# A change to a kernel

A Trainium2 kernel in raw Bass. Each change is traced through the code before it is run; then its result is given, and at the end why.

## The inputs

From the reference program:

~~~python
kernel_name = 'mk_xattn_seq_d2_seqx_r4_96f1b7'
~~~

The reference program's inputs, by name, type and shape:

~~~text
x: float32 [8, 256, 256]
ctx_1024: float32 [8, 256, 256]
L0_xattn_mmha_wq: float32 [256, 256]
L0_xattn_mmha_wq_b: float32 [256]
L0_xattn_mmha_wk: float32 [256, 256]
L0_xattn_mmha_wk_b: float32 [256]
L0_xattn_mmha_wv: float32 [256, 256]
L0_xattn_mmha_wv_b: float32 [256]
L0_xattn_mmha_wo: float32 [256, 256]
L0_xattn_mmha_wo_b: float32 [256]
L0_xattn_mha_wq: float32 [256, 256]
L0_xattn_mha_wq_b: float32 [256]
L0_xattn_mha_wk: float32 [256, 256]
L0_xattn_mha_wk_b: float32 [256]
L0_xattn_mha_wv: float32 [256, 256]
L0_xattn_mha_wv_b: float32 [256]
L0_xattn_mha_wo: float32 [256, 256]
L0_xattn_mha_wo_b: float32 [256]
L0_xattn_ln1_g: float32 [256]
L0_xattn_ln1_b: float32 [256]
L0_xattn_ln2_g: float32 [256]
L0_xattn_ln2_b: float32 [256]
L0_xattn_ln3_g: float32 [256]
L0_xattn_ln3_b: float32 [256]
L0_xattn_ffn_w1: float32 [256, 1024]
L0_xattn_ffn_b1: float32 [1024]
L0_xattn_ffn_w2: float32 [1024, 256]
L0_xattn_ffn_b2: float32 [256]
L1_xattn_sa_wq: float32 [256, 256]
L1_xattn_sa_bq: float32 [256]
L1_xattn_sa_wk: float32 [256, 256]
L1_xattn_sa_bk: float32 [256]
L1_xattn_sa_wv: float32 [256, 256]
L1_xattn_sa_bv: float32 [256]
L1_xattn_sa_wo: float32 [256, 256]
L1_xattn_sa_bo: float32 [256]
L1_xattn_ca_wq: float32 [256, 256]
L1_xattn_ca_bq: float32 [256]
L1_xattn_ca_wk: float32 [256, 256]
L1_xattn_ca_bk: float32 [256]
L1_xattn_ca_wv: float32 [256, 256]
L1_xattn_ca_bv: float32 [256]
L1_xattn_ca_wo: float32 [256, 256]
L1_xattn_ca_bo: float32 [256]
L1_xattn_ln1_g: float32 [256]
L1_xattn_ln1_b: float32 [256]
L1_xattn_ln2_g: float32 [256]
L1_xattn_ln2_b: float32 [256]
L1_xattn_ln3_g: float32 [256]
L1_xattn_ln3_b: float32 [256]
L1_xattn_router_w: float32 [256, 8]
L1_xattn_router_b: float32 [8]
L1_xattn_e_w1: float32 [8, 256, 1024]
L1_xattn_e_b1: float32 [8, 1024]
L1_xattn_e_w2: float32 [8, 1024, 256]
L1_xattn_e_b2: float32 [8, 256]
~~~

## The kernel

This version passes the check below. Parts that the changes do not touch are left out, as marked.

~~~python
from contextlib import ExitStack
import numpy as np
import concourse.bass as bass
from concourse import mybir
F32 = mybir.dt.float32
F32R = mybir.dt.float32r
BF16 = mybir.dt.bfloat16
U32 = mybir.dt.uint32
I32 = mybir.dt.int32
ALU = mybir.AluOpType
ACT = mybir.ActivationFunctionType
AX_X = mybir.AxisListType.X
P = 128
B, S, D = 8, 256, 256
H, DK = 16, 16
FF, E = 1024, 8
TILES = S // P
KC = D // P
FC = FF // P
HPC = H // KC
LANES = 4
TURNS = B // LANES
CALLS = 4
NCALL = CALLS * LANES
ALL_TILES = B * TILES
EPS = 1e-5
SCALE = DK ** -0.5
MASKED = -1e30
GROUP = 256
GT = GROUP // P
TOP = 2
REGION = 2 * B * S
EXPERT_TILES = REGION // GROUP
SLOT_TILES = (TOP * B * S + E * (GROUP - 1)) // GROUP
assert SLOT_TILES % 2 == 1
PAIRS = SLOT_TILES // 2
PLACES = SLOT_TILES + 2
X_TILES = E * EXPERT_TILES + 1
WRITTEN_AT_FIRST = 16
FFN, FINAL = "ffn", "final"
LAG = {"scalar": {"ctx": 0, "T": 0.0, "q": 1.3, "k": 0, "v": 1.0, "out_T": 0.5, "up": 0.7, "head": 0.3, "shift": 0.5, "final_T": 0.5},
# ... lines 42 to 44 left out
MAX_PACE = 0.75
CAUSAL = (True, False, True, False)
# ... lines 47 to 87 left out
STEPS = sorted((step for s in range(NCALL + 3) for step in plan_slot(s)), key=lambda step: step[0])
def count_steps():
    place, total = {}, {}
    for _, kind, lane, arg in STEPS:
        place[kind, lane, arg] = total.get(kind, 0)
        total[kind] = total.get(kind, 0) + 1
    return place, total
PLACE, TOTAL = count_steps()
WORK_BANKS = 2
FREE_AT_FIRST = 1
USES = {"ctx": 1, "T": 1, "q": 1, "k": 1, "v": 1, "shift": 1, "turn": 2, "out_T": 1, "wo": 1, "up": 1, "down": 1, "final_T": 1, "router": 1, "rank": 1}
def count_work():
    uses, n = {}, 0
    for _, kind, lane, arg in STEPS:
        for j in range(USES.get(kind, 0)):
            uses[kind, lane, arg, j] = (n, n % WORK_BANKS, n // WORK_BANKS)
            n += 1
    return uses, n, [len(range(b, n, WORK_BANKS)) for b in range(WORK_BANKS)]
WORK, WORK_TOTAL, WORK_PER_BANK = count_work()
def build(nc, t, out):
    with ExitStack() as ctx:
        def sb(name, shape, dt=F32):
            return ctx.enter_context(nc.sbuf_tensor(name, shape, dt))
        x_rows = nc.dram_tensor("x_rows", [B, S, D], F32).ap()
        slots_x = nc.dram_tensor("slots_x", [X_TILES * GROUP, D], F32).ap()
        ident = sb("ident", [P, P])
        minus_half = sb("minus_half", [P, TILES])
        eps = sb("eps", [P, TILES])
        top = sb("top", [P, ALL_TILES, E])
        slot_of = sb("slot_of", [P, TOP, ALL_TILES], U32)
        next_slot = sb("next_slot", [P, E])
        zeros = sb("zeros", [P, S])
        attention_part(nc, t, x_rows, slots_x, zeros, ident, minus_half, eps, top, slot_of, next_slot)
        moe_part(nc, t, out, x_rows, slots_x, zeros, ident, minus_half, top, slot_of, next_slot)
def attention_part(nc, t, x_rows, slots_x, zeros, ident, minus_half, eps, top, slot_of, next_slot):
    with ExitStack() as ctx:
        def sb(name, shape, dt=F32):
            return ctx.enter_context(nc.sbuf_tensor(name, shape, dt))
        def ring(n, name, shape, dt=F32):
            return [sb(f"{name}{i}", shape, dt) for i in range(n)]
        def psum(name):
            return ctx.enter_context(nc.psum_tensor(name, [P, 512], F32))
        def sem(name):
            return ctx.enter_context(nc.semaphore(name))
        wq = [sb(f"wq{c}", [P, KC, D]) for c in range(CALLS)]
        wk = [sb(f"wk{c}", [P, KC, D]) for c in range(CALLS)]
        wv = [sb(f"wv{c}", [P, KC, D]) for c in range(CALLS)]
        wo = [sb(f"wo{c}", [P, KC, D]) for c in range(CALLS)]
        w1 = sb("w1", [P, KC, FF])
        w2 = sb("w2", [P, FC, D])
        bq = sb("bq", [P, CALLS, KC])
        bk = sb("bk", [P, CALLS, KC])
        b1 = sb("b1", [P, FC])
        bv = sb("bv", [P, CALLS, KC])
        bo = sb("bo", [P, CALLS, D])
        b2 = sb("b2", [P, D])
        pre = {0: "L0_xattn_ln1", 1: "L0_xattn_ln2", FFN: "L0_xattn_ln3"}
        pre_gain = {k: sb(f"pre_gain_{k}", [P, KC]) for k in pre}
        pre_shift = {k: sb(f"pre_shift_{k}", [P, KC]) for k in pre}
        post = {3: "L1_xattn_ln1", FINAL: "L1_xattn_ln2"}
        gain = {k: sb(f"gain_{k}", [P, D]) for k in post}
        shift = {k: sb(f"shift_{k}", [P, D]) for k in post}
        ident_b = sb("ident_b", [P, P], BF16)
        mask_qk = sb("mask_qk", [P, P], BF16)
        x = ring(LANES, "x", [P, TILES, D])
        cT = ring(LANES, "cT", [P, KC, S])
        q_stack = ring(3, "q_stack", [P, HPC, S], F32R)
        k_stack = ring(3, "k_stack", [P, HPC, S], F32R)
        v = ring(3, "v", [P, TILES, H, 2 * DK])
        ctx_in = ring(2, "ctx_in", [P, TILES, D])
        h = ring(2, "h", [P, TILES, D])
        hT = ring(2, "hT", [P, KC, S])
        u = ring(2, "u", [P, H // 4, S])
        q_hi, q_lo, k_hi, k_lo = (sb(n, [P, KC, S], F32R) for n in ("q_hi", "q_lo", "k_hi", "k_lo"))
        router_w = sb("router_w", [P, KC, E])
        router_b = sb("router_b", [P, E])
        iota_e = sb("router_iota", [P, E])
        before = sb("before", [P, P], BF16)
        ones = sb("ones", [P, P], BF16)
        logits = sb("logits", [P, TILES, E])
        ordered = sb("ordered", [P, TILES, E])
        index = sb("index", [P, TILES, E], U32)
        index_f = sb("index_f", [P, TILES, TOP])
        chosen = [sb(f"chosen{i}", [P, TILES, E]) for i in range(TOP)]
        both = sb("both", [P, TILES * E], BF16)
        slot_e = sb("slot_e", [P, TILES, E])
        slot_chosen = [sb(f"slot_chosen{i}", [P, TILES, E]) for i in range(TOP)]
        slot_f = sb("slot_f", [P, TOP, TILES])
        slots = [sb(f"slots{i}", [P, TOP, TILES], U32) for i in range(LANES)]
        neg_max = sb("neg_max", [P, TILES, H])
        neg_max_T = sb("neg_max_T", [H, S], F32R)
        probs = ring(8, "probs", [P, TILES * S])
        inv_sum = sb("inv_sum", [P, TILES, H])
        o = sb("o", [P, TILES, D])
        oT = sb("oT", [P, KC, S])
        hidden = sb("hidden", [P, FC, S])
        stats = sb("stats", [P, TILES, 6])
        mean_var = sb("mean_var", [P, TILES, 2])
        var_eps = sb("var_eps", [P, TILES])
        rstd = sb("rstd", [P, TILES])
# ... lines 188 to 216 left out
        shift_T_ready = sem("shift_T_ready")
        shift_stacked = [sem(f"shift_stacked{i}") for i in range(3)]
        s1_full = sem("s1_full")
        s1_free = [sem(f"s1_free{i}") for i in range(2)]
# ... lines 221 to 234 left out
        zeroed = sem("zeroed")
        gate = sem("scatter_gate")
        masked = sem("masked")
        stored = sem("stored")
        def nth(it, kind, lane, arg):
            return it * TOTAL[kind] + PLACE[kind, lane, arg] + 1
        def filled(it, kind, lane, arg, j=0):
            return it * WORK_TOTAL + WORK[kind, lane, arg, j][0] + 1
        def bank(kind, lane, arg, j=0):
            return work[WORK[kind, lane, arg, j][1]]
        def freed(kind, lane, arg, j=0):
            return work_free[WORK[kind, lane, arg, j][1]]
        def bank_uses(it, kind, lane, arg, j=0):
            _, b, k = WORK[kind, lane, arg, j]
            return it * WORK_PER_BANK[b] + k + FREE_AT_FIRST
        def call(it, n):
            return it * NCALL + n
        def run(it, step, lag):
            own = [(at + lag.get(kind, 0), kind, lane, arg) for at, kind, lane, arg in STEPS if kind in step]
            for _, kind, lane, arg in sorted(own, key=lambda one: one[0]):
                step[kind](it, lane, arg)
        def exps_done(it, n, hd):
            return call(it, n) * H + hd + 1 + len(s2)
        def buffer_uses(it, n):
            return it * len(range(n % 3, NCALL, 3)) + n // 3 + 1
        STACK_LOADS = 13
        SCATTER = 16 * TOP * TILES
        layers = ["L0_xattn_mmha_w{}", "L0_xattn_mha_w{}", "L1_xattn_sa_w{}", "L1_xattn_ca_w{}"]
        biases = ["L0_xattn_mmha_w{}_b", "L0_xattn_mha_w{}_b", "L1_xattn_sa_b{}", "L1_xattn_ca_b{}"]
        CALL_ROWS = 2 * KC + 2
        FIRST_ROWS = CALL_ROWS + 2
        REST_ROWS = (CALLS - 1) * CALL_ROWS + 2 + 2 * (len(pre) - 1) + 2 * len(post) + 2
        def load_biases(engine, c, done):
            with nc.allow_non_contiguous_dma(reason="biases, one for each partition"):
                for dst, key in ((bq, "q"), (bk, "k")):
                    for half in range(KC):
                        src = t[biases[c].format(key)].rearrange("(c i d) -> c d i", c=KC, d=DK)[half]
                        engine.dma_start(dst[:, c, half:half + 1], src.rearrange("d (i a) -> d i a", a=1)).then_inc(done, 16)
                engine.dma_start(bv[:, c, :], t[biases[c].format("v")].rearrange("(k p) -> p k", p=P)).then_inc(done, 16)
            engine.dma_start(bo[:, c, :], t[biases[c].format("o")].partition_broadcast(P)).then_inc(done, 16)
        def load_pre(engine, k, done):
            with nc.allow_non_contiguous_dma(reason="gains and shifts, one for each partition"):
                engine.dma_start(pre_gain[k][:], t[pre[k] + "_g"].rearrange("(k p) -> p k", p=P)).then_inc(done, 16)
                engine.dma_start(pre_shift[k][:], t[pre[k] + "_b"].rearrange("(k p) -> p k", p=P)).then_inc(done, 16)
        block = ctx.enter_context(nc.Block())
        @block.sync
        def _(sp):
            def rows_of(src, it, lane):
                return src.rearrange("b (t p) d -> p (b t) d", p=P)[:, bass.ds((it * LANES + lane) * TILES, TILES), :]
            def load_x(it, lane):
                sp.dma_start(x[lane][:], rows_of(t["x"], it, lane)).then_inc(x_in[lane], 16)
            def load_context(it, lane):
                sp.dma_start(ctx_in[lane % 2][:], rows_of(t["ctx_1024"], it, lane)).then_inc(ctx_loaded[lane % 2], 16)
            load_x(0, 0)
            for c in range(CALLS):
                for w, key in ((raw_q, "q"), (raw_k, "k")):
                    sp.dma_start(w[c][:], t[layers[c].format(key)].rearrange("(k p) n -> p k n", p=P)).then_inc(loaded_qk[c], 16)
                if c == 0:
                    load_context(0, 0)
            for c in range(CALLS):
                for w, key in ((wv, "v"), (wo, "o")):
                    sp.dma_start(w[c][:], t[layers[c].format(key)].rearrange("(k p) n -> p k n", p=P)).then_inc(loaded_vo[c], 16)
                if c == 0:
                    load_x(0, 1)
                    load_context(0, 1)
            for w, name in ((w1, "L0_xattn_ffn_w1"), (w2, "L0_xattn_ffn_w2")):
                sp.dma_start(w[:], t[name].rearrange("(k p) n -> p k n", p=P)).then_inc(loaded_ffn, 16)
            for k in (1, FFN):
                load_pre(sp, k, loaded_rest)
            for c in range(1, CALLS):
                load_biases(sp, c, loaded_rest)
            for k, name in post.items():
                sp.dma_start(gain[k][:], t[name + "_g"].partition_broadcast(P)).then_inc(loaded_rest, 16)
                sp.dma_start(shift[k][:], t[name + "_b"].partition_broadcast(P)).then_inc(loaded_rest, 16)
            with nc.allow_non_contiguous_dma(reason="1024 biases"):
                sp.dma_start(b1[:], t["L0_xattn_ffn_b1"].rearrange("(f p) -> p f", p=P)).then_inc(loaded_rest, 16)
            sp.dma_start(b2[:], t["L0_xattn_ffn_b2"].partition_broadcast(P)).then_inc(loaded_rest, 16)
            sp.dma_start(router_w[:], t["L1_xattn_router_w"].rearrange("(k p) n -> p k n", p=P)).then_inc(loaded_rest, 16)
            sp.dma_start(router_b[:], t["L1_xattn_router_b"].partition_broadcast(P)).then_inc(loaded_rest, 16)
            sp.wait_ge(consts, 1)
            sp.dma_start(slots_x[E * REGION:E * REGION + GROUP, :].rearrange("(g p) d -> p g d", p=P), zeros[:].unsqueeze(1).to_broadcast([P, GT, D])).then_inc(zeroed, 16)
            def stack_q(it, lane, c):
                buf = (c * LANES + lane) % 3
                sp.wait_ge(q_hi_ready, nth(it, "q", lane, c))
                for half in range(KC):
                    for row in (0, 2 * DK):
                        at = half * 64 + row
                        sp.dma_start(q_stack[buf][at:at + DK].bitcast(F32), q_hi[:, half, :].bitcast(F32)).then_inc(stacked[buf], 16)
                rows = q_stack[buf][3 * DK:3 * DK + 65:64].bitcast(F32)
                sp.dma_start(rows, zeros[0:2].unsqueeze(1).to_broadcast([2, HPC, S])).then_inc(stacked[buf], 16)
                sp.wait_ge(q_lo_ready, nth(it, "q", lane, c))
                for half in range(KC):
                    at = half * 64 + DK
                    sp.dma_start(q_stack[buf][at:at + DK].bitcast(F32), q_lo[:, half, :].bitcast(F32)).then_inc(stacked[buf], 16)
            def stack_k(it, lane, c):
                buf = (c * LANES + lane) % 3
                sp.wait_ge(k_hi_ready, nth(it, "k", lane, c))
                for half in range(KC):
                    for row in (0, DK):
                        at = half * 64 + row
                        sp.dma_start(k_stack[buf][at:at + DK].bitcast(F32), k_hi[:, half, :].bitcast(F32)).then_inc(stacked[buf], 16)
                sp.wait_ge(k_lo_ready, nth(it, "k", lane, c))
                for half in range(KC):
                    at = half * 64 + 2 * DK
                    sp.dma_start(k_stack[buf][at:at + DK].bitcast(F32), k_lo[:, half, :].bitcast(F32)).then_inc(stacked[buf], 16)
            def stack_shift(it, lane, c):
                sp.wait_ge(shift_T_ready, nth(it, "shift", lane, c))
                buf = (c * LANES + lane) % 3
                rows = q_stack[buf][3 * DK:3 * DK + 65:64].bitcast(F32)
                sp.dma_start(rows, neg_max_T[:].bitcast(F32)).then_inc(shift_stacked[buf], 16)
            def next_context(it, lane, _):
                sp.wait_ge(ctx_T_ready, nth(it, "ctx", lane, 0))
                if lane < 2:
                    load_context(it, lane + 2)
                else:
                    load_context((it + 1) % TURNS, lane - 2)
            def store(it, lane, _):
                sp.wait_ge(work_full, filled(it, "final_T", lane, FINAL))
                sp.dma_start(rows_of(x_rows, it, lane), x[lane][:]).then_inc(stored, 16)
            def load(it, lane, when):
                if when == "late":
                    sp.wait_ge(x_free[lane - 2], it + FREE_AT_FIRST)
                    load_x(it, lane)
                else:
                    sp.wait_ge(scattered[lane], SCATTER * (it + 1))
                    load_x((it + 1) % TURNS, lane)
            with sp.Fori(0, TURNS) as it:
                run(it, {"ctx": next_context, "q": stack_q, "k": stack_k, "shift": stack_shift, "store": store, "load": load}, LAG["sync"])
            sp.wait_ge(zeroed, 16)
            sp.wait_ge(stored, 16 * B)
            for lane in (0, 1):
                sp.wait_ge(x_in[lane], 16 * (TURNS + 1))
            for lane in range(LANES):
                sp.wait_ge(scattered[lane], SCATTER * TURNS)
            for i in range(2):
                sp.wait_ge(ctx_loaded[i], 16 * (2 * TURNS + 1))
        @block.gpsimd
        def _(pool):
            pool.memset(ident[:], 0.0)
            pool.memset(minus_half[:], -0.5)
            pool.memset(eps[:], EPS)
            pool.memset(mask_qk[:], 0.0)
            pool.memset(ident_b[:], 0.0)
            pool.memset(zeros[:], 0.0)
            pool.memset(ones[:], 1.0)
            pool.iota(iota_e[:], pattern=[[1, E]], base=0, channel_multiplier=0, allow_small_or_imprecise_dtypes=True)
            pool.iota(next_slot[:], pattern=[[REGION, E]], base=0, channel_multiplier=0, allow_small_or_imprecise_dtypes=True)
            for buf in v:
                pool.memset(buf[:], 1.0)
            pool.memset(k_stack[2][:].bitcast(F32), 1.0)
            pool.memset(q_stack[2][:].bitcast(F32), 0.0)
            pool.drain()
            for m in (ident, ident_b):
                pool.affine_select(out=m[:], in_=m[:], compare_op=ALU.not_equal, fill=1.0, base=0, pattern=[[-1, P]], channel_multiplier=1)
            pool.affine_select(out=before[:], in_=ones[:], compare_op=ALU.is_gt, fill=0.0, base=0, pattern=[[1, P]], channel_multiplier=-1)
            pool.affine_select(out=mask_qk[:], in_=mask_qk[:], compare_op=ALU.is_ge, fill=MASKED, base=0, pattern=[[-1, P]], channel_multiplier=1)
            pool.drain()
            pool.sem_inc(consts, 1)
            def inverse_root(it, lane, stage):
                pool.wait_ge(var_ready, nth(it, "ln", lane, stage))
                pool.tensor_tensor(var_eps[:], mean_var[:, :, 1], eps[:], ALU.add)
                pool.drain()
                pool.tensor_tensor(rstd[:], var_eps[:], minus_half[:], ALU.pow).then_inc(rstd_ready, 1)
            pool.wait_ge(loaded_rows, 16 * FIRST_ROWS)
            def add_bias(it, lane, stage):
                if stage == 1 and lane == 0:
                    pool.wait_ge(loaded_rest, 16 * REST_ROWS)
                pool.wait_ge(work_full, filled(it, "T", lane, stage))
                row = b2[:] if stage == FFN else bo[:, stage, :]
                pool.tensor_tensor(x[lane][:], x[lane][:], row.unsqueeze(1).to_broadcast([P, TILES, D]), ALU.add).then_inc(x_biased, 1)
            def mask(it, lane, arg):
                c, hd = arg
                pool.wait_ge(probs_ready, exps_done(it, c * LANES + lane, hd))
                pool.sem_inc(gate, 1)
                blocks = probs[hd % 8][:].rearrange("p (k s) -> p k s", k=TILES)[:, :, 0:P]
                pool.affine_select(out=blocks, in_=blocks, compare_op=ALU.is_ge, fill=0.0, base=0, pattern=[[0, TILES], [1, P]], channel_multiplier=-1).then_inc(masked, 1)
            def scatter(it, lane, stage):
                pool.wait_ge(slots_ready, nth(it, "rank", lane, stage))
                pool.sem_inc(gate, 1)
                for i in range(TILES):
                    for j in range(TOP):
                        pool.indirect_dma_start(slots_x, bass.IndirectOffsetOnAxis(ap=slots[lane][:, j, i:i + 1], axis=0), x[lane][:, i, :], None).then_inc(scattered[lane], 16)
            def free_x(it, lane, _):
                pool.wait_ge(scattered[lane], SCATTER * (it + 1))
                pool.sem_inc(x_free[lane - 2], 1)
            with pool.Fori(0, TURNS) as it:
                run(it, {"ln": inverse_root, "T": add_bias, "mask": mask, "scatter": scatter, "free": free_x}, LAG["gpsimd"])
        @block.tensor
        def _(pe):
            for free in (*x_free, *work_free, *s1_free, *u_ready, *weighed):
                pe.sem_inc(free, FREE_AT_FIRST)
            pe.sem_inc(probs_ready, len(s2))
            pe.wait_ge(consts, 1)
            def take(it, kind, lane, arg, j=0):
                pe.wait_ge(freed(kind, lane, arg, j), bank_uses(it, kind, lane, arg, j))
                return bank(kind, lane, arg, j)
            def transpose_rows(dst, src):
                for k in range(KC):
                    for i in range(TILES):
                        last = pe.transpose(dst[:, k * S + i * P:k * S + (i + 1) * P], src[:, i, k * P:(k + 1) * P], ident[:])
                return last
            def ctx_T(it, lane, _):
                pe.wait_ge(ctx_loaded[lane % 2], 16 * (it * 2 + lane // 2 + 1))
                transpose_rows(take(it, "ctx", lane, 0), ctx_in[lane % 2]).then_inc(work_full, 1)
            def rows_T(it, lane, stage):
                if stage == 2:
                    pe.wait_ge(x_ready, it * (TOTAL["wo"] + TOTAL["down"]) + X_PLACE["down", lane, FFN] + 1)
                    src = x[lane]
                else:
                    pe.wait_ge(h_ready, nth(it, "ln", lane, stage))
                    src = x[lane] if stage == 3 else h[lane % 2]
                transpose_rows(take(it, "T", lane, stage), src).then_inc(work_full, 1)
            def project(it, kind, lane, c, w, src):
                dst = take(it, kind, lane, c)
                for half in range(KC):
                    for k in range(KC):
                        last = pe.matmul(dst[:, half * S:(half + 1) * S], w[c][:, k, half * P:(half + 1) * P], src[:, k, :], start=(k == 0), stop=(k == KC - 1))
                last.then_inc(work_full, 1)
            def project_q(it, lane, c):
                pe.wait_ge(reordered, c + 1)
                pe.wait_ge(hT_ready, nth(it, "T", lane, c))
                project(it, "q", lane, c, wq, hT[lane % 2])
            def project_k(it, lane, c):
                if not CAUSAL[c]:
                    pe.wait_ge(ctx_T_ready, nth(it, "ctx", lane, 0))
                project(it, "k", lane, c, wk, hT[lane % 2] if CAUSAL[c] else cT[lane])
            def project_rows(it, kind, lane, arg, w, src, chunks):
                dst = take(it, kind, lane, arg)
                for i in range(TILES):
                    for k in range(chunks):
                        last = pe.matmul(dst[:, i * D:(i + 1) * D], src[:, k, i * P:(i + 1) * P], w[:, k, :], start=(k == 0), stop=(k == chunks - 1))
                last.then_inc(work_full, 1)
            def project_v(it, lane, c):
                if lane == 0:
                    pe.wait_ge(loaded_vo[c], 16 * 2)
                project_rows(it, "v", lane, c, wv[c], hT[lane % 2] if CAUSAL[c] else cT[lane], KC)
            def scores_for_max(it, lane, arg):
                c, hd = arg
                n = c * LANES + lane
                if hd == 0:
                    pe.wait_ge(stacked[n % 3], 16 * STACK_LOADS * buffer_uses(it, n))
                pe.wait_ge(s1_free[hd % 2], call(it, n) * (H // 2) + hd // 2 + FREE_AT_FIRST)
                i, r = hd % HPC, 64 * (hd // HPC)
                dst = s1[hd % 2]
                for qt in range(TILES):
                    keys = (qt + 1) * P if CAUSAL[c] else S
                    last = pe.matmul(dst[:, qt * S:qt * S + keys], q_stack[n % 3][r:r + 4 * DK, i, qt * P:(qt + 1) * P],
                                     k_stack[n % 3][r:r + 4 * DK, i, 0:keys], start=True, stop=not CAUSAL[c])
                    if CAUSAL[c]:
                        last = pe.matmul(dst[:, qt * S + qt * P:qt * S + keys], ident_b[:], mask_qk[:], start=False, stop=True)
                last.then_inc(s1_full, 1)
            def shift_T(it, lane, c):
                n = c * LANES + lane
                for i in range(2):
                    pe.wait_ge(s1_free[i], (call(it, n) + 1) * (H // 2) + FREE_AT_FIRST)
                dst = take(it, "shift", lane, c)
                for qt in range(TILES):
                    last = pe.transpose(dst[0:H, qt * P:(qt + 1) * P], neg_max[:, qt, :], ident[:])
                last.then_inc(work_full, 1)
            def scores(it, lane, arg):
                c, hd = arg
                n = c * LANES + lane
                if hd == 0:
                    pe.wait_ge(shift_stacked[n % 3], 16 * buffer_uses(it, n))
                pe.wait_ge(probs_ready, exps_done(it, n, hd - len(s2)))
                i, r = hd % HPC, 64 * (hd // HPC)
                dst = s2[hd % 2]
                for kt in range(TILES):
                    q0 = kt * P if CAUSAL[c] else 0
                    last = pe.matmul(dst[:, kt * S:kt * S + S - q0], k_stack[n % 3][r:r + 4 * DK, i, kt * P:(kt + 1) * P],
                                     q_stack[n % 3][r:r + 4 * DK, i, q0:S], start=True, stop=True)
                last.then_inc(s2_full, 1)
            def weigh_values(it, lane, arg):
                c, g = arg
                n = c * LANES + lane
                dst, at = pv[g // 2], (g % 2) * S
                if g == 0:
                    pe.wait_ge(v_ready, nth(it, "v", lane, c))
                if g % 2 == 0:
                    pe.wait_ge(u_ready[g // 2], call(it, n) + FREE_AT_FIRST)
                if CAUSAL[c]:
                    pe.wait_ge(masked, nth(it, "mask", lane, (c, 4 * g + 3)))
                else:
                    pe.wait_ge(probs_ready, exps_done(it, n, 4 * g + 3))
                for kt in range(TILES):
                    q0 = kt * P if CAUSAL[c] else 0
                    for j in range(4):
                        hd = 4 * g + j
                        last = pe.matmul(dst[32 * j:32 * j + 32, at + q0:at + S], v[n % 3][:, kt, hd, :],
                                         probs[hd % 8][:, kt * S:kt * S + S - q0], start=(kt == 0), stop=(kt == TILES - 1))
                last.then_inc(weighed[g % 2], 1)
            def turn(it, lane, c):
                n = c * LANES + lane
                for i in range(2):
                    pe.wait_ge(u_ready[i], call(it, n) + 1 + FREE_AT_FIRST)
                for qt in range(TILES):
                    dst = take(it, "turn", lane, c, qt)
                    for g in range(H // 4):
                        last = pe.transpose(dst[:, g * P:(g + 1) * P], u[n % 2][:, g, qt * P:(qt + 1) * P], ident[:])
                    last.then_inc(work_full, 1)
            def out_T(it, lane, c):
                pe.wait_ge(o_ready, nth(it, "turn", lane, c))
                transpose_rows(take(it, "out_T", lane, c), o).then_inc(work_full, 1)
            def out_project(it, lane, c):
                pe.wait_ge(oT_ready, nth(it, "out_T", lane, c))
                project_rows(it, "wo", lane, c, wo[c], oT, KC)
            def final_T(it, lane, stage):
                pe.wait_ge(h_ready, nth(it, "ln", lane, stage))
                transpose_rows(take(it, "final_T", lane, stage), x[lane]).then_inc(work_full, 1)
            def router(it, lane, stage):
                pe.wait_ge(final_T_ready, nth(it, "final_T", lane, stage))
                dst = take(it, "router", lane, stage)
                for i in range(TILES):
                    for k in range(KC):
                        last = pe.matmul(dst[:, i * E:(i + 1) * E], hT[lane % 2][:, k, i * P:(i + 1) * P], router_w[:, k, :], start=(k == 0), stop=(k == KC - 1))
                last.then_inc(work_full, 1)
            def rank(it, lane, stage):
                pe.wait_ge(both_ready, nth(it, "router", lane, stage))
                dst = take(it, "rank", lane, stage)
                pe.matmul(dst[:, 0:TILES * E], before[:], both[:], start=True, stop=True)
                pe.matmul(dst[:, TILES * E:2 * TILES * E], ones[:], both[:], start=True, stop=True).then_inc(work_full, 1)
            def up(it, lane, j):
                if j == 0:
                    pe.wait_ge(loaded_ffn, 16 * 2)
                    pe.wait_ge(hT_ready, nth(it, "T", lane, FFN))
                dst = take(it, "up", lane, j)
                for m in range(2):
                    f = 2 * j + m
                    for k in range(KC):
                        last = pe.matmul(dst[:, m * S:(m + 1) * S], w1[:, k, f * P:(f + 1) * P], hT[lane % 2][:, k, :], start=(k == 0), stop=(k == KC - 1))
                last.then_inc(work_full, 1)
            def down(it, lane, _):
                pe.wait_ge(hidden_ready, nth(it, "up", lane, FC // 2 - 1))
                project_rows(it, "down", lane, FFN, w2, hidden, FC)
# ... lines 569 to 573 left out
        def _(act):
# ... lines 575 to 577 left out
            def ctx_T(it, lane, _):
                act.wait_ge(work_full, filled(it, "ctx", lane, 0))
                act.activation(cT[lane][:].rearrange("p k s -> p (k s)"), bank("ctx", lane, 0)[:], ACT.Copy).then_inc(freed("ctx", lane, 0), 1)
                act.drain()
                act.sem_inc(ctx_T_ready, 1)
# ... lines 583 to 595 left out
            def final_T(it, lane, stage):
                act.wait_ge(work_full, filled(it, "final_T", lane, stage))
                act.activation(hT[lane % 2][:].rearrange("p k s -> p (k s)"), bank("final_T", lane, stage)[:], ACT.Copy).then_inc(final_T_ready, 1)
                act.drain()
                act.sem_inc(freed("final_T", lane, stage), 1)
            def hi_part(kind, dst, bias, ready):
                def step(it, lane, c):
                    act.wait_ge(work_full, filled(it, kind, lane, c))
                    for half in range(KC):
                        last = act.activation(dst[:, half, :], bank(kind, lane, c)[:, half * S:(half + 1) * S], ACT.Identity, bias=bias[:, c, half:half + 1])
                    last.then_inc(ready, 1)
                return step
            def shift_T(it, lane, c):
                act.wait_ge(work_full, filled(it, "shift", lane, c))
                act.activation(neg_max_T[:], bank("shift", lane, c)[0:H, 0:S], ACT.Copy).then_inc(shift_T_ready, 1)
                act.drain()
                act.sem_inc(freed("shift", lane, c), 1)
            def values(it, lane, c):
                act.wait_ge(work_full, filled(it, "v", lane, c))
                act.activation(v[(c * LANES + lane) % 3][:, :, :, 0:DK], bank("v", lane, c)[:].rearrange("p (t h d) -> p t h d", t=TILES, d=DK), ACT.Copy).then_inc(freed("v", lane, c), 1)
                act.drain()
                act.sem_inc(v_ready, 1)
            def out_T(it, lane, c):
                act.wait_ge(work_full, filled(it, "out_T", lane, c))
                for k in range(KC):
                    last = act.activation(oT[:, k, :], bank("out_T", lane, c)[:, k * S:(k + 1) * S], ACT.Identity, bias=bv[:, c, k:k + 1])
                last.then_inc(oT_ready, 1)
                act.drain()
                act.sem_inc(freed("out_T", lane, c), 1)
            def up(it, lane, j):
                act.wait_ge(work_full, filled(it, "up", lane, j))
                for m in range(2):
                    f = 2 * j + m
                    act.activation(hidden[:, f, :], bank("up", lane, j)[:, m * S:(m + 1) * S], ACT.Relu, bias=b1[:, f:f + 1])
                act.drain()
                act.sem_inc(freed("up", lane, j), 1)
                act.sem_inc(hidden_ready, 1)
            def exps(it, lane, arg):
                c, hd = arg
                n = c * LANES + lane
                width = S + P if CAUSAL[c] else TILES * S
                act.wait_ge(s2_full, call(it, n) * H + hd + 1)
                if hd % 4 == 0:
                    act.wait_ge(weighed[hd // 4 % 2], call(it, n) * 2 + hd // 8 + FREE_AT_FIRST)
                act.activation(probs[hd % 8][:, 0:width], s2[hd % 2][:, 0:width], ACT.Exp, scale=SCALE).then_inc(probs_ready, 1)
            with act.Fori(0, TURNS) as it:
                run(it, {"ctx": ctx_T, "v": values, "T": rows_T, "q": hi_part("q", q_hi, bq, q_hi_ready), "k": hi_part("k", k_hi, bk, k_hi_ready),
                              "shift": shift_T, "head": exps, "out_T": out_T, "up": up, "final_T": final_T}, LAG["scalar"])
        @block.vector
        def _(dve):
            for i in range(2):
                dve.memset(k_stack[i][:].bitcast(F32), 1.0)
                dve.memset(q_stack[i][:].bitcast(F32), 0.0)
            dve.drain()
            for c in range(CALLS):
                dve.wait_ge(loaded_qk[c], 16 * 2)
                for w, raw in ((wq, raw_q), (wk, raw_k)):
                    for k in range(KC):
                        for half in range(KC):
                            last = dve.tensor_copy(w[c][:, k, half * P:(half + 1) * P].rearrange("p (d i) -> p d i", d=DK),
                                                   raw[c][:, k, half * P:(half + 1) * P].rearrange("p (i d) -> p d i", d=DK))
                last.then_inc(reordered, 1)
            dve.drain()
            dve.wait_ge(loaded_rows, 16 * FIRST_ROWS)
            dve.wait_ge(consts, 1)
            def norm(it, lane, stage):
                if stage == 0:
                    dve.wait_ge(x_in[lane], 16 * (it + 1))
                src = x[lane]
                for i in range(TILES):
                    dve.bn_stats(stats[:, i, :], src[:, i, :])
                dve.drain()
                for i in range(TILES):
                    dve.bn_aggr(mean_var[:, i, :], stats[:, i, :])
                dve.drain()
                dve.sem_inc(var_ready, 1)
            def centre(it, lane, stage):
                for i in range(TILES):
                    dve.scalar_tensor_tensor(out=centred[:, i, :], in0=x[lane][:, i, :], scalar=mean_var[:, i, 0:1], in1=gain[stage][:], op0=ALU.subtract, op1=ALU.mult)
                dve.drain()
            def apply_norm(it, lane, stage):
                src = x[lane]
                dve.wait_ge(rstd_ready, nth(it, "ln", lane, stage))
                for i in range(TILES):
                    if stage in post:
                        last = dve.scalar_tensor_tensor(out=src[:, i, :], in0=centred[:, i, :], scalar=rstd[:, i:i + 1], in1=shift[stage][:], op0=ALU.mult, op1=ALU.add)
                    else:
                        last = dve.tensor_scalar(h[lane % 2][:, i, :], src[:, i, :], mean_var[:, i, 0:1], rstd[:, i:i + 1], ALU.subtract, ALU.mult)
                last.then_inc(h_ready, 1)
                dve.drain()
            def lo_part(kind, hi, dst, bias, hi_ready, ready):
                def step(it, lane, c):
                    if c == 1 and lane == 0:
                        dve.wait_ge(loaded_rest, 16 * REST_ROWS)
                    dve.wait_ge(hi_ready, nth(it, kind, lane, c))
                    for half in range(KC):
                        dve.scalar_tensor_tensor(out=dst[:, half, :], in0=bank(kind, lane, c)[:, half * S:(half + 1) * S], scalar=bias[:, c, half:half + 1],
                                                 in1=hi[:, half, :].bitcast(F32), op0=ALU.add, op1=ALU.subtract)
                    dve.drain()
                    dve.sem_inc(ready, 1)
                    dve.sem_inc(freed(kind, lane, c), 1)
                return step
            def row_max(it, lane, arg):
                c, hd = arg
                n = c * LANES + lane
                dve.wait_ge(s1_full, call(it, n) * H + hd + 1)
                src = s1[hd % 2]
                if CAUSAL[c]:
                    dve.tensor_reduce(neg_max[:, 0, hd:hd + 1], src[:, 0:P], AX_X, ALU.max, negate=True)
                    last = dve.tensor_reduce(neg_max[:, 1, hd:hd + 1], src[:, S:2 * S], AX_X, ALU.max, negate=True)
                else:
                    last = dve.tensor_reduce(neg_max[:, :, hd], src[:].rearrange("p (t s) -> p t s", t=TILES), AX_X, ALU.max, negate=True)
                last.then_inc(s1_free[hd % 2], 1)
            def copy_out(it, lane, arg):
                c, i = arg
                n = c * LANES + lane
                dve.wait_ge(weighed[1], call(it, n) * 2 + i + 1 + FREE_AT_FIRST)
                dve.tensor_copy(u[n % 2][:, 2 * i:2 * i + 2, :].rearrange("p g s -> p (g s)"), pv[i][:]).then_inc(u_ready[i], 1)
            def normalise(it, lane, c):
                for qt in range(TILES):
                    dve.wait_ge(work_full, filled(it, "turn", lane, c, qt))
                    src = bank("turn", lane, c, qt)[:].rearrange("p (h e) -> p h e", e=2 * DK)
                    dve.reciprocal(inv_sum[:, qt, :], src[:, :, DK])
                    dve.drain()
                    dve.tensor_tensor(o[:, qt, :].rearrange("p (h d) -> p h d", d=DK), src[:, :, 0:DK],
                                      inv_sum[:, qt, :].unsqueeze(2).to_broadcast([P, H, DK]), ALU.mult).then_inc(freed("turn", lane, c, qt), 1)
                dve.drain()
                dve.sem_inc(o_ready, 1)
            def residual(it, kind, lane, arg, stage):
                dve.wait_ge(work_full, filled(it, kind, lane, arg))
                dve.wait_ge(x_biased, nth(it, "T", lane, stage))
                dve.tensor_tensor(x[lane][:], x[lane][:], bank(kind, lane, arg)[:].rearrange("p (t d) -> p t d", t=TILES), ALU.add).then_inc(x_ready, 1)
                dve.drain()
                dve.sem_inc(freed(kind, lane, arg), 1)
# ... lines 730 to 771 left out
def count_residuals():
    place, n = {}, 0
    for _, kind, lane, arg in STEPS:
        if kind in ("wo", "down"):
            place[kind, lane, arg] = n
            n += 1
    return place
X_PLACE = count_residuals()
def moe_part(nc, t, out, x_rows, slots_x, zeros, ident, minus_half, top, slot_of, next_slot):
    with ExitStack() as ctx:
        def sb(name, shape, dt=F32):
            return ctx.enter_context(nc.sbuf_tensor(name, shape, dt))
        def two(name, shape, dt=F32):
            return [sb(f"{name}{i}", shape, dt) for i in range(2)]
        def sem(name):
            return ctx.enter_context(nc.semaphore(name))
# ... lines 788 to 821 left out
        b2_e = two("e_b2_", [P, D])
        rows = two("rows", [P, GT, D])
        rows_hi, rows_lo = two("rows_hi", [P, KC, GROUP], F32R), two("rows_lo", [P, KC, GROUP], F32R)
        hidden = sb("e_hidden", [P, FC, GROUP])
        hidden_hi, hidden_lo = two("e_hidden_hi", [P, FC, GROUP], F32R), two("e_hidden_lo", [P, FC, GROUP], F32R)
        result = two("result", [P, GT, D])
        GOT = 4
# ... lines 829 to 835 left out
        bank = [ctx.enter_context(nc.psum_tensor(f"moe{i}", [P, 512], F32)) for i in range(8)]
        up_bank, down_bank, turn_bank = bank[0:4], bank[4:6], bank[6:8]
        slots_y = nc.dram_tensor("slots_y", [SLOT_TILES * GROUP, D], F32).ap()
# ... lines 839 to 875 left out
        QUARTERS = FC // 2
        last_tile = SLOT_TILES - 1
        def zero_tails(engine, experts, done):
            engine.wait_ge(counted, 1)
            for e in experts:
                at = engine.value_load(free_slot[0:1, e:e + 1], min_val=0, max_val=E * REGION - GROUP)
                engine.dma_start(slots_x[bass.ds(at, GROUP), :].rearrange("(g p) d -> p g d", p=P), zeros[:].unsqueeze(1).to_broadcast([P, GT, D])).then_inc(done, 16)
        block = ctx.enter_context(nc.Block())
        @block.sync
        def _(sp):
            with nc.allow_non_contiguous_dma(reason="biases"):
                sp.dma_start(b1[:], t["L1_xattn_e_b1"].rearrange("e (f p) -> p e f", p=P)).then_inc(b1_loaded, 16)
            w1_rows = t["L1_xattn_e_w1"].rearrange("e (k p) n -> p (e k) n", p=P)
            w2_rows = t["L1_xattn_e_w2"].rearrange("e (k p) n -> p (e k) n", p=P)
            def expert(s):
                return sp.value_load(tile_expert[0:1, bass.ds(s, 1)], min_val=0, max_val=E - 1)
            def source(s):
                return sp.value_load(tile_source[0:1, bass.ds(s, 1)], min_val=0, max_val=E * EXPERT_TILES)
            def fetch_first(e, i):
                sp.dma_start(w1[i][:], w1_rows[:, bass.ds(e * KC, KC), :]).then_inc(w1_loaded[i], 16)
            def fetch_second(e, i):
                sp.dma_start(w2[i][:], w2_rows[:, bass.ds(e * FC, FC), :]).then_inc(w2_loaded[i], 16)
            def fetch_bias(e, i):
                sp.dma_start(b2_e[i][:].unsqueeze(1), t["L1_xattn_e_b2"][bass.ds(e, 1), :].partition_broadcast(P)).then_inc(b2_loaded[i], 16)
            def fetch_rows(at, i):
                sp.dma_start(rows[i][:], x_tiles[:, bass.ds(at * GT, GT), :]).then_inc(rows_loaded[i], 16)
            def write(s, i):
                sp.wait_ge(result_ready, s + 1)
                sp.dma_start(y_tiles[:, bass.ds(s * GT, GT), :], result[i][:]).then_inc(written[i], 16)
# ... lines 905 to 920 left out
            def step(n, i, e, at):
                sp.wait_ge(rows_T_full, n + 1)
                fetch_rows(at, i)
                sp.wait_ge(w1_lo_ready, (n + 1) * QUARTERS)
                fetch_first(e, i)
                sp.wait_ge(w2_lo_ready, (n + 1) * QUARTERS)
                fetch_second(e, i)
# ... lines 928 to 952 left out
        def _(pool):
            pool.iota(iota_e[:], pattern=[[1, E]], base=0, channel_multiplier=0, allow_small_or_imprecise_dtypes=True)
            pool.iota(iota_s[:], pattern=[[1, PLACES]], base=0, channel_multiplier=0, allow_small_or_imprecise_dtypes=True)
            pool.drain()
            pool.sem_inc(made, 1)
            zero_tails(pool, range(E // 2, E), tails_zeroed_too)
            def second_high(i, nth):
                pool.wait_ge(w2_loaded[i], 16 * nth)
                pool.sem_inc(gate, 1)
                for q in range(QUARTERS):
                    pool.tensor_copy(w2_hi[i][:, 2 * q:2 * q + 2, :], w2[i][:, 2 * q:2 * q + 2, :]).then_inc(w2_hi_ready, 1)
# ... lines 964 to 972 left out
            def inverse_root(b):
                pool.wait_ge(var_ready, b + 1)
                pool.tensor_tensor(rstd[:], var_eps[:], minus_half[:], ALU.pow).then_inc(rstd_ready, 1)
# ... lines 976 to 986 left out
        def _(pe):
            def turn(n, i, nth):
                pe.wait_ge(rows_loaded[i], 16 * nth)
                for k in range(KC):
                    for m in range(GT):
                        last = pe.transpose(turn_bank[i][:, k * GROUP + m * P:k * GROUP + (m + 1) * P], rows[i][:, m, k * P:(k + 1) * P], ident[:])
                last.then_inc(rows_T_full, 1)
            def pair_products(dst, lhs, rhs, first, end):
                for m, (a, b) in enumerate(((0, 0), (1, 0), (0, 1))):
                    last = pe.matmul(dst, lhs[a], rhs[b], start=first and m == 0, stop=end and m == 2)
                return last
# ... lines 998 to 1009 left out
            def down(n, i):
                for m in range(GT):
                    for f in range(FC):
                        if m == 0 and f % 2 == 0:
                            pe.wait_ge(w2_lo_ready, n * QUARTERS + f // 2 + 1)
                            pe.wait_ge(hidden_lo_ready, n * QUARTERS + f // 2 + 1)
                        last = pair_products(down_bank[i][:, m * D:(m + 1) * D], [h[i][:, f, m * P:(m + 1) * P] for h in (hidden_hi, hidden_lo)],
                                             [w[i][:, f, :] for w in (w2_hi, w2_lo)], f == 0, f == FC - 1)
                last.then_inc(down_full, 1)
# ... lines 1019 to 1030 left out
            def first_high(i, nth, q):
                if q == 0:
                    act.wait_ge(w1_loaded[i], 16 * nth)
                cols = slice(q * 2 * P, (q + 1) * 2 * P)
                act.activation(w1_hi[i][:, :, cols], w1[i][:, :, cols], ACT.Copy).then_inc(w1_hi_ready, 1)
            def rows_high(n, i):
                act.wait_ge(rows_T_full, n + 1)
                act.activation(rows_hi[i][:].rearrange("p k g -> p (k g)"), turn_bank[i][:], ACT.Copy).then_inc(rows_hi_ready, 1)
# ... lines 1039 to 1066 left out
            def then(_):
                dve.drain()
# ... lines 1069 to 1093 left out
            def fetch_bias(s, i):
                e = dve.value_load(tile_expert[0:1, bass.ds(s, 1)], min_val=0, max_val=E - 1)
                dve.tensor_copy(b1_e[i][:].unsqueeze(1), b1[:, bass.ds(e, 1), :]).then_inc(b1_ready, 1)
            def first_low(s, i, q):
                dve.wait_ge(w1_hi_ready, s * QUARTERS + q + 1)
                cols = slice(q * 2 * P, (q + 1) * 2 * P)
                dve.tensor_tensor(w1_lo[i][:, :, cols], w1[i][:, :, cols], w1_hi[i][:, :, cols].bitcast(F32), ALU.subtract).then_inc(w1_lo_ready, 1)
            def second_low(s, i, q):
                dve.wait_ge(w2_hi_ready, s * QUARTERS + q + 1)
                dve.tensor_tensor(w2_lo[i][:, 2 * q:2 * q + 2, :], w2[i][:, 2 * q:2 * q + 2, :], w2_hi[i][:, 2 * q:2 * q + 2, :].bitcast(F32), ALU.subtract).then_inc(w2_lo_ready, 1)
            def rows_low(n, i):
                dve.wait_ge(rows_hi_ready, n + 1)
                dve.tensor_tensor(rows_lo[i][:].rearrange("p k g -> p (k g)"), turn_bank[i][:], rows_hi[i][:].bitcast(F32).rearrange("p k g -> p (k g)"), ALU.subtract).then_inc(rows_lo_ready, 1)
            def hidden_low(n, i, q):
                dve.wait_ge(hidden_hi_ready, n * QUARTERS + q + 1)
                dve.tensor_tensor(hidden_lo[i][:, 2 * q:2 * q + 2, :], hidden[:, 2 * q:2 * q + 2, :], hidden_hi[i][:, 2 * q:2 * q + 2, :].bitcast(F32), ALU.subtract).then_inc(hidden_lo_ready, 1)
            def add_bias(n, i, nth):
                dve.wait_ge(b2_loaded[i], 16 * nth)
                dve.wait_ge(written[i], 16 * nth)
                dve.wait_ge(down_full, n + 1)
                dve.tensor_tensor(result[i][:], down_bank[i][:].rearrange("p (g d) -> p g d", g=GT), b2_e[i][:].unsqueeze(1).to_broadcast([P, GT, D]), ALU.add).then_inc(result_ready, 1)
            def shares():
                dve.wait_ge(exps, 1)
                then(dve.tensor_reduce(total[:], gap[:], AX_X, ALU.add))
                then(dve.reciprocal(total[:], total[:]))
                then(dve.tensor_tensor(gap[:, :, 0:TOP], gap[:, :, 0:TOP], total[:].unsqueeze(2).to_broadcast([P, ALL_TILES, TOP]), ALU.mult))
                dve.tensor_tensor(ratio[:], gap[:, :, 1], gap[:, :, 0], ALU.subtract).then_inc(gaps, 1)
                dve.wait_ge(exps, 2)
                then(dve.tensor_scalar(total[:], ratio[:], 1.0, None, ALU.add))
                then(dve.reciprocal(share[:, :, 0], total[:]))
                then(dve.tensor_tensor(share[:, :, 1], ratio[:], share[:, :, 0], ALU.mult))
# ... lines 1125 to 1136 left out
            def step(n, i):
                fetch_bias(n + 1, 1 - i)
                for q in range(QUARTERS):
                    first_low(n + 1, 1 - i, q)
                    hidden_low(n, i, q)
                rows_low(n + 1, 1 - i)
                for q in range(QUARTERS):
                    second_low(n, i, q)
# ... lines 1145 to 1188 left out
_OUT = ((B, S, D), "float32")
def kernel(**inputs):
    from concourse import bacc
    from concourse.bass_utils import run_bass_kernel_spmd
    nc = bacc.Bacc("TRN2", target_bir_lowering=False, num_devices=1)
    arrays, tensors = {}, {}
    for name, value in inputs.items():
        a = np.ascontiguousarray(value)
        arrays[f"in_{name}"] = a
        tensors[name] = nc.dram_tensor(f"in_{name}", a.shape, mybir.dt.from_np(a.dtype), kind="ExternalInput").ap()
    out = nc.dram_tensor("out_0", _OUT[0], F32, kind="ExternalOutput").ap()
# ... lines 1200 to 1203 left out
~~~

## The check

Each version is built for the chip and then run in the instruction-level simulator with its race detector on. The run must end, and the outputs must be finite and agree with the reference within bounds. A version can fail by a data race, a semaphore race, a deadlock, NaN or inf, wrong values, a read of memory that it has not written, or a refusal by the build. The simulator fills memory that was never written with NaN and refuses most reads of bytes that still belong to an earlier tile. The race detector takes semaphore waits and drains, with what follows from them, as order. Queue order serves between TensorE's matmuls and transposes, except in the row-tile case below; on another engine it does not order a compute instruction's write after an earlier compute instruction's read, whatever the distance. It also counts as data races, when nothing orders them, two engines on one PSUM bank and 32-partition quadrant, reads included; two matmuls from different row tiles of one tiling mode into one bank and quadrant; and two Pool instructions in which different Q7 cores both read or both write the same 16 partitions, the cores being counted from each operand's start partition. A wait on an engine's compute instruction covers its earlier compute instructions. Most reads of SBUF or PSUM bytes last written under another tensor's name are refused, padding included.

## Change 1, to the kernel above

~~~diff
--- before.py
+++ after.py
@@ -147,8 +147,8 @@
         post = {3: "L1_xattn_ln1", FINAL: "L1_xattn_ln2"}
         gain = {k: sb(f"gain_{k}", [P, D]) for k in post}
         shift = {k: sb(f"shift_{k}", [P, D]) for k in post}
-        ident_b = sb("ident_b", [P, P], BF16)
-        mask_qk = sb("mask_qk", [P, P], BF16)
+        ident_b = sb("ident_b", [P, KC, P], BF16)
+        mask_qk = sb("mask_qk", [P, KC, P], BF16)
         x = ring(LANES, "x", [P, TILES, D])
         cT = ring(LANES, "cT", [P, KC, S])
         q_stack = ring(3, "q_stack", [P, HPC, S], F32R)
@@ -268,7 +268,7 @@
             with nc.allow_non_contiguous_dma(reason="biases, one for each partition"):
                 for dst, key in ((bq, "q"), (bk, "k")):
                     for half in range(KC):
-                        src = t[biases[c].format(key)].rearrange("(c i d) -> c d i", c=KC, d=DK)[half]
+                        src = t[biases[c].format(key)].rearrange("(i c d) -> c d i", c=KC, d=DK)[half]
                         engine.dma_start(dst[:, c, half:half + 1], src.rearrange("d (i a) -> d i a", a=1)).then_inc(done, 16)
                 engine.dma_start(bv[:, c, :], t[biases[c].format("v")].rearrange("(k p) -> p k", p=P)).then_inc(done, 16)
             engine.dma_start(bo[:, c, :], t[biases[c].format("o")].partition_broadcast(P)).then_inc(done, 16)
@@ -340,8 +340,9 @@
             def stack_shift(it, lane, c):
                 sp.wait_ge(shift_T_ready, nth(it, "shift", lane, c))
                 buf = (c * LANES + lane) % 3
-                rows = q_stack[buf][3 * DK:3 * DK + 65:64].bitcast(F32)
-                sp.dma_start(rows, neg_max_T[:].bitcast(F32)).then_inc(shift_stacked[buf], 16)
+                for half in range(KC):
+                    row = 3 * DK + 64 * half
+                    sp.dma_start(q_stack[buf][row:row + 1].bitcast(F32), neg_max_T[half:H:KC].bitcast(F32)).then_inc(shift_stacked[buf], 16)
             def next_context(it, lane, _):
                 sp.wait_ge(ctx_T_ready, nth(it, "ctx", lane, 0))
                 if lane < 2:
@@ -384,10 +385,14 @@
             pool.memset(k_stack[2][:].bitcast(F32), 1.0)
             pool.memset(q_stack[2][:].bitcast(F32), 0.0)
             pool.drain()
-            for m in (ident, ident_b):
-                pool.affine_select(out=m[:], in_=m[:], compare_op=ALU.not_equal, fill=1.0, base=0, pattern=[[-1, P]], channel_multiplier=1)
+            pool.affine_select(out=ident[:], in_=ident[:], compare_op=ALU.not_equal, fill=1.0, base=0, pattern=[[-1, P]], channel_multiplier=1)
+            for row in range(0, P, 64):
+                for j in range(KC):
+                    pool.affine_select(out=ident_b[row:row + 64, j, :], in_=ident_b[row:row + 64, j, :], compare_op=ALU.not_equal, fill=1.0, base=64 * j, pattern=[[-1, P]], channel_multiplier=1)
             pool.affine_select(out=before[:], in_=ones[:], compare_op=ALU.is_gt, fill=0.0, base=0, pattern=[[1, P]], channel_multiplier=-1)
-            pool.affine_select(out=mask_qk[:], in_=mask_qk[:], compare_op=ALU.is_ge, fill=MASKED, base=0, pattern=[[-1, P]], channel_multiplier=1)
+            for row in range(0, P, 64):
+                for j in range(KC):
+                    pool.affine_select(out=mask_qk[row:row + 64, j, :], in_=mask_qk[row:row + 64, j, :], compare_op=ALU.is_ge, fill=MASKED, base=64 * j, pattern=[[-1, P]], channel_multiplier=1)
             pool.drain()
             pool.sem_inc(consts, 1)
             def inverse_root(it, lane, stage):
@@ -474,14 +479,15 @@
                 if hd == 0:
                     pe.wait_ge(stacked[n % 3], 16 * STACK_LOADS * buffer_uses(it, n))
                 pe.wait_ge(s1_free[hd % 2], call(it, n) * (H // 2) + hd // 2 + FREE_AT_FIRST)
-                i, r = hd % HPC, 64 * (hd // HPC)
+                i, r = hd // KC, 64 * (hd % KC)
                 dst = s1[hd % 2]
                 for qt in range(TILES):
                     keys = (qt + 1) * P if CAUSAL[c] else S
                     last = pe.matmul(dst[:, qt * S:qt * S + keys], q_stack[n % 3][r:r + 4 * DK, i, qt * P:(qt + 1) * P],
                                      k_stack[n % 3][r:r + 4 * DK, i, 0:keys], start=True, stop=not CAUSAL[c])
                     if CAUSAL[c]:
-                        last = pe.matmul(dst[:, qt * S + qt * P:qt * S + keys], ident_b[:], mask_qk[:], start=False, stop=True)
+                        for j in range(KC):
+                            last = pe.matmul(dst[:, qt * S + qt * P:qt * S + keys], ident_b[r:r + 64, j, :], mask_qk[r:r + 64, j, :], start=False, stop=j == KC - 1)
                 last.then_inc(s1_full, 1)
             def shift_T(it, lane, c):
                 n = c * LANES + lane
@@ -495,9 +501,9 @@
                 c, hd = arg
                 n = c * LANES + lane
                 if hd == 0:
-                    pe.wait_ge(shift_stacked[n % 3], 16 * buffer_uses(it, n))
+                    pe.wait_ge(shift_stacked[n % 3], 16 * KC * buffer_uses(it, n))
                 pe.wait_ge(probs_ready, exps_done(it, n, hd - len(s2)))
-                i, r = hd % HPC, 64 * (hd // HPC)
+                i, r = hd // KC, 64 * (hd % KC)
                 dst = s2[hd % 2]
                 for kt in range(TILES):
                     q0 = kt * P if CAUSAL[c] else 0
@@ -653,7 +659,7 @@
                     for k in range(KC):
                         for half in range(KC):
                             last = dve.tensor_copy(w[c][:, k, half * P:(half + 1) * P].rearrange("p (d i) -> p d i", d=DK),
-                                                   raw[c][:, k, half * P:(half + 1) * P].rearrange("p (i d) -> p d i", d=DK))
+                                                   raw[c][:, k, :].rearrange("p (i c d) -> p c d i", c=KC, d=DK)[:, half])
                 last.then_inc(reordered, 1)
             dve.drain()
             dve.wait_ge(loaded_rows, 16 * FIRST_ROWS)
~~~

### Trace

1. The hunks, in order.
- Hunk 1: `ident_b` and `mask_qk` grow from [128, 128] to [128, 2, 128] bf16, 256 bytes more per partition each.
- Hunk 2: the `bq`/`bk` source order becomes `(i c d)`, so head = 2i + half.
- Hunk 3: `stack_shift` issues two DMAs, from `neg_max_T[half:H:KC]` into `q_stack` rows 48 and 112; `shift_stacked` gains 32 per call.
- Hunk 4: eight Pool `affine_select`s on 64-partition halves fill `ident_b` and `mask_qk`, with `base=64 * j`.
- Hunk 5: `scores_for_max` uses `i = hd // 2`, `r = 64 * (hd % 2)`; the mask becomes two K=64 matmuls at row `r` into `s1[hd % 2]`.
- Hunk 6: `scores` waits for `16 * KC * buffer_uses`, with the same new `i, r`, into `s2[hd % 2]`.
- Hunk 7: the weight reorder reads `raw[c][:, k, :]` as `(i c d)` and selects `[:, half]`.

2. Is the head mapping consistent? Raw column = 16·head + d. Hunk 7 splits it as 32i + 16c + d, so head = 2i + c. The copy writes `w` column half·128 + 8d + i from head 2i + half. The source view is [128, 16, 8] with steps 1 and 32, matching the destination shape. `project` puts that column on partition 8d + i of half `half`. Hunk 2 gives the bias for partition 8d + i from element 32i + 16·half + d, the same head. `stack_q` and `stack_k` copy partition 8d + i to row half·64 + d, slot i. Head 0: i=0, r=0. Head 7: i=3, r=64. Head 15: i=7, r=64. Each finds head 2i + half. `v`, `probs`, `neg_max` and `wo` stay in natural head order under `hd`.

3. Do the shift rows land on the right heads? `row_max` writes `neg_max[:, :, hd]`; the transpose puts head hd on partition hd of `neg_max_T`. `neg_max_T[0:16:2]` is heads 0, 2, …, 14, eight partitions of 256, going to row 48 as [1, 8, 256]: slot i gets head 2i. `neg_max_T[1:16:2]` goes to row 112: slot i gets head 2i+1. The partition step stands in dim 0, where the Trainium skill ("DMA: Bandwidth & Descriptors") says a DMA takes its partition from; the mis-addressing it warns of concerns later dims. The one-row-step rule is stated for compute engines. All 16 partitions are written by ScalarE's `shift_T` before `shift_T_ready`, which both DMAs follow.

4. Can `shift_stacked` be met early? Buffer 0: n=0 waits for 32, n=3 for 64, n=15 of trip 0 for 32·6 = 192; trip 1, n=15: uses = 6+5+1 = 12, wait 384. Each wait is the full sum of both DMAs of every call so far. The next call on that buffer, n+3 within a trip, issues its shift DMAs only after `shift_T_ready`, which follows TensorE's `shift_T` for that call, itself after that call's `scores_for_max` read stacks that overwrote those of call n. Their place after `scores(n, 0)` comes from `plan_slot`, which is left out. `STACK_LOADS` is 4+1+2 (q) plus 4+2 (k) = 13, untouched. The readers of `neg_max_T` are now two DMAs, and the wait of 32 per use covers both.

5. Are the mask operands right? If the channel index counts from the operand's start, partition row+p holds `ident_b[.., j, m]` = 1 where 64j + p − m = 0, and `mask_qk[.., j, n]` = 0 where 64j + p − n ≥ 0, else −1e30. The matmul sum over j and p gives out[m, n] = mask of query m = 64j + p against key n, for both r. Whether the index is relative, the Trainium skill does not say. With an absolute index r=64 would mask the wrong rows of the maximum only. The accumulation: the score matmul has `start=True` over columns 0..127 (qt=0) and 256..511 (qt=1); the mask matmuls add at 0..127 and 384..511, where bits are set. j=0 adds zeros to queries 64–127, j=1 zeros to 0–63.

6. Do row tiles meet in one bank? Now `r = 64 * (hd % 2)` and `dst = s1[hd % 2]`: `s1[0]` and `s2[0]` see only row 0, `s1[1]` and `s2[1]` only row 64. The mask matmuls take both operands at partition `r` with K=64, the same row tile as the score matmul. Reuse of a bank is behind `s1_free` and `probs_ready`. No bank gets two row tiles.

7. Who initialises the larger constants? `pool.memset(mask_qk[:], 0.0)` and `pool.memset(ident_b[:], 0.0)` cover the new shapes, and `pool.drain()` follows before the selects. TensorE reads them after `pe.wait_ge(consts, 1)`, raised after the second drain.

8. What are the neighbours of the eight new Pool instructions? Between the two drains stand ten selects with no wait among them. For `ident_b` the order is:
- A: partitions 0–63, j=0; start partition 0.
- B: partitions 0–63, j=1; start partition 0.
- C: partitions 64–127, j=0; start partition 64.
- D: partitions 64–127, j=1; start partition 64.
The bytes of A to D are disjoint, so there is no plain overlap. The check has a further rule: two Pool instructions in which different Q7 cores both read or both write the same 16 partitions race, cores being counted from each operand's start partition.

9. The cores by that count. For `ident[:]`, start 0, partitions 64–79 belong to core 4, 80–95 to core 5, up to core 7. For C, start 64, partitions 64–79 belong to core 0, 80–95 to core 1, 96–111 to core 2, 112–127 to core 3. A and B agree with each other (cores 0–3 on 0–63), and C and D agree with each other. But the `ident` select reads and writes partitions 64–79 through core 4, and C reads and writes partitions 64–79 through core 0. Only A and B lie between them, no drain and no wait. The same pair recurs: D (core 0 on 64–79) is directly followed by the `before[:]` select (core 4 on 64–79), and that by the `mask_qk[64:128]` selects. The Trainium skill ("GPSIMD Engine Reference") says consecutive Pool instructions are no barrier between cores: a core starts its next share while others still work on the earlier one. The rule as worded names partitions, not bytes, so different tensors do not exempt the pair. In the passing version all four selects start at partition 0, so every partition kept one core. If the detector also demanded common bytes, the only such pairs would be memset against select, which the drain orders, and nothing would be reported.

10. Weighing. Mapping, counts, accumulation and row tiles close in steps 2 to 7. Open at build: the stepped-partition DMA source of step 3, with no printed rule against it. The unordered pair of step 9, the `ident` select against `ident_b[64:128, 0, :]`, lies in the Pool prologue, on every schedule and before any loop work. The forecast is a data race between Pool instructions, with a pass as the alternative should the rule need common bytes.

Verdict before the run: it fails with a data race (chance of passing: 42 in 100).

### Result

The version failed with a data race.

~~~text
RaceCondition: Serialization hazard (Pool instruction with Q7 core 4 reading SBUF partitions 64-79 then Pool instruction with Q7 core 0 reading SBUF partitions 64-79): the earlier instruction is Pool instruction #20 and engine Pool is only synchronized with Pool instructions through #19 when the current instruction issues; two Q7 cores both reading, or both writing, the same 16 SBUF partitions at the same time can corrupt data and hang the Pool engine (seen on trn2 hardware). Make the Pool engine wait for the earlier instruction's completion before it issues the current one.
Earlier instruction:
I-584 :  PL TensorScalarAffineSelect out=[dt.float32@ident_set:[[128, 128], [1, 128]]] in=[R[Pool_val_1065353216_585], dt.float32@ident_set:[[128, 128], [1, 128]]] base=0 pattern=[[-1, 128]] channel_multiplier=1 compare_op=AluOpType.not_equal fill_value=nan 
Current instruction:
I-593 :  PL TensorScalarAffineSelect out=[dt.bfloat16@ident_b_set+16384:[[256, 64], [1, 128]]] in=[R[Pool_val_1065353216_594], dt.bfloat16@ident_b_set+16384:[[256, 64], [1, 128]]] base=0 pattern=[[-1, 128]] channel_multiplier=1 compare_op=AluOpType.not_equal fill_value=nan 
~~~

## Trying a fix

Step 9 found it: #20 is the `ident[:]` select, core 4 on partitions 64-79; the current select starts `ident_b` at partition 64, core 0. A drain must part every start-0 select from every start-64 one, `before` and `mask_qk` included; grouping by `row` needs one.

~~~diff
--- before.py
+++ after.py
@@ -387,12 +387,10 @@
             pool.drain()
             pool.affine_select(out=ident[:], in_=ident[:], compare_op=ALU.not_equal, fill=1.0, base=0, pattern=[[-1, P]], channel_multiplier=1)
+            pool.affine_select(out=before[:], in_=ones[:], compare_op=ALU.is_gt, fill=0.0, base=0, pattern=[[1, P]], channel_multiplier=-1)
             for row in range(0, P, 64):
                 for j in range(KC):
                     pool.affine_select(out=ident_b[row:row + 64, j, :], in_=ident_b[row:row + 64, j, :], compare_op=ALU.not_equal, fill=1.0, base=64 * j, pattern=[[-1, P]], channel_multiplier=1)
-            pool.affine_select(out=before[:], in_=ones[:], compare_op=ALU.is_gt, fill=0.0, base=0, pattern=[[1, P]], channel_multiplier=-1)
-            for row in range(0, P, 64):
-                for j in range(KC):
                     pool.affine_select(out=mask_qk[row:row + 64, j, :], in_=mask_qk[row:row + 64, j, :], compare_op=ALU.is_ge, fill=MASKED, base=64 * j, pattern=[[-1, P]], channel_multiplier=1)
-            pool.drain()
+                pool.drain()
             pool.sem_inc(consts, 1)
             def inverse_root(it, lane, stage):
~~~

Between the memset drain and the first new drain all six selects start at partition 0; the four behind it start at partition 64, and the second drain stands before `consts` and the loop. No pair with different cores stays unordered. Values, counts and space do not change. What remains is a fault the race hid: an absolute channel index at start 64, or a race in the new shift DMAs or row tiles. None shows in the code, so a pass is likely. Chance of passing: 86 in 100.

The patched version passed the check.

The run confirms that one added drain, with the selects grouped by start partition, is enough in the simulator; the patched version was not run on a chip. The patch cures the fault and keeps the whole change. It gives up any overlap of the `row` 0 selects of `ident_b` and `mask_qk` with the `row` 64 ones, which share no partition. So the try was too strict in asking for a drain between every start-0 select and every start-64 one: the rule asks it only of `ident[:]` and `before[:]` against the start-64 selects. Moving `before[:]` ahead was not tested apart from the drain.

## Why change 1 failed

The deciding rule comes from the check and the message: two unordered Pool instructions race when different Q7 cores, counted from each operand's start partition, both read or both write the same 16 partitions. Common bytes are not needed. In the original kernel all four selects started at partition 0, so each partition kept one core. The message reports corruption and hangs seen on trn2 hardware, so harm on a chip is likely; not run.

The trace in hindsight. Step 9 decided it. The result settles the doubt of steps 9 and 10. Step 9 passes over the two `mask_qk[0:64]` selects, which stand between `before[:]` and the `mask_qk[64:128]` ones; they order nothing, so that pair was unordered all the same.

The patched version adds a drain and regroups the selects, leaving their operands alone, so the build accepts the stepped `neg_max_T[half:H:KC]` DMA, and mapping, counts and mask pass in the simulator. Step 5's relative-or-absolute channel index is not shown directly. Its account of the absolute case is loose: at `r` = 64, j=0 would still mask queries 64–127 rightly and j=1 would add only zeros, so queries 0–63 would be left unmasked in the maximum. Of the later pairs named in step 9, `before[:]` now runs ahead of both row-64 groups, and a drain stands between. Step 4 rested on the left-out `plan_slot`; step 5's mask values, and the zeros it has j=0 and j=1 add, assumed the relative index; its argument about the set bits does not need it.

To carry over. When a change moves the start partition of a Pool instruction's operand, as splitting the instruction by partitions does, count the Q7 cores from each operand's start partition. Where two Pool instructions have different cores both reading, or both writing, the same 16 partitions, even on different tensors, check that a drain or a wait on the earlier one's completion stands between them.
